# A change to a kernel

A Trainium2 kernel in Tile. Each change is traced through the code before it is run; then its result is given, and at the end why.

## The inputs

From the reference program:

~~~python
kernel_name = 'mk_gnn_preln_d1_gnn_r8_1a2732'
def setup_inputs(seed: int=0):
    np.random.seed(seed)
    _w = jnp.asarray
    def _rec_inputs():
        import jax
        import jax.numpy as jnp
        _gk = jax.random.key(seed)
        x = -0.0001394 + 0.9999 * jax.random.normal(jax.random.fold_in(_gk, 1), (6250, 768), jnp.float32)
        src = jax.random.randint(jax.random.fold_in(_gk, 2), (100000,), 0, 6250, jnp.int32)
        dst = jax.random.randint(jax.random.fold_in(_gk, 3), (100000,), 0, 6250, jnp.int32)
        _o = jnp.argsort(dst, stable=True)
        src = src[_o]
        dst = dst[_o]
        return (x, src, dst)
    x, src, dst = _rec_inputs()
    def _L0_gnn_setup():
        import jax, jax.numpy as jnp
        import numpy as np
        N = 6250
        E = 200000
        IN_DIM = 768
        HID = 256
        OUT_DIM = 768
        HEADS = 4
        NEG_SLOPE = 0.2
        def gat_conv(x, src, dst, W, a_src, a_dst, bias, heads):
            n = x.shape[0]
            h = (x @ W).reshape(n, heads, -1)
            alpha_s = (h * a_src[None]).sum(-1)
            alpha_d = (h * a_dst[None]).sum(-1)
            e = jax.nn.leaky_relu(alpha_s[src] + alpha_d[dst], NEG_SLOPE)
            m = jax.ops.segment_max(e, dst, num_segments=n)
            e = jnp.exp(e - m[dst])
            denom = jax.ops.segment_sum(e, dst, num_segments=n)
            alpha = e / (denom[dst] + 1e-16)
            out = jax.ops.segment_sum(h[src] * alpha[:, :, None], dst, num_segments=n)
            return out.reshape(n, -1) + bias
        key = jax.random.key(seed)
        ks = jax.random.split(key, 12)
        C1 = HID // HEADS
        x = jax.random.normal(ks[0], (N, IN_DIM), dtype=jnp.float32)
        edge_index = jax.random.randint(ks[1], (2, E), 0, N, dtype=jnp.int64)
        sc = lambda f: 1.0 / np.sqrt(f)
        W1 = jax.random.normal(ks[2], (IN_DIM, HEADS * C1), jnp.float32) * sc(IN_DIM)
        a_src1 = jax.random.normal(ks[3], (HEADS, C1), jnp.float32) * sc(C1)
        a_dst1 = jax.random.normal(ks[4], (HEADS, C1), jnp.float32) * sc(C1)
        b1 = jnp.zeros((HEADS * C1,), jnp.float32)
        W2 = jax.random.normal(ks[5], (HID, HID), jnp.float32) * sc(HID)
        a_src2 = jax.random.normal(ks[6], (1, HID), jnp.float32) * sc(HID)
        a_dst2 = jax.random.normal(ks[7], (1, HID), jnp.float32) * sc(HID)
        b2 = jnp.zeros((HID,), jnp.float32)
        Wm1 = jax.random.normal(ks[8], (HID, HID), jnp.float32) * sc(HID)
        bm1 = jnp.zeros((HID,), jnp.float32)
        Wm2 = jax.random.normal(ks[9], (HID, OUT_DIM), jnp.float32) * sc(HID)
        bm2 = jnp.zeros((OUT_DIM,), jnp.float32)
        return {'x': x, 'edge_index': edge_index, 'W1': W1, 'a_src1': a_src1, 'a_dst1': a_dst1, 'b1': b1, 'W2': W2, 'a_src2': a_src2, 'a_dst2': a_dst2, 'b2': b2, 'Wm1': Wm1, 'bm1': bm1, 'Wm2': Wm2, 'bm2': bm2}
    _L0_gnn_all = _L0_gnn_setup()
    _L0_gnn_in = {k: v for k, v in _L0_gnn_all.items() if k in ('W1', 'a_src1', 'a_dst1', 'b1', 'W2', 'a_src2', 'a_dst2', 'b2', 'Wm1', 'bm1', 'Wm2', 'bm2')}
    del _L0_gnn_all
    return {'x': x, 'src': src, 'dst': dst, 'L0_gnn_W1': _L0_gnn_in['W1'], 'L0_gnn_a_src1': _L0_gnn_in['a_src1'], 'L0_gnn_a_dst1': _L0_gnn_in['a_dst1'], 'L0_gnn_b1': _L0_gnn_in['b1'], 'L0_gnn_W2': _L0_gnn_in['W2'], 'L0_gnn_a_src2': _L0_gnn_in['a_src2'], 'L0_gnn_a_dst2': _L0_gnn_in['a_dst2'], 'L0_gnn_b2': _L0_gnn_in['b2'], 'L0_gnn_Wm1': _L0_gnn_in['Wm1'], 'L0_gnn_bm1': _L0_gnn_in['bm1'], 'L0_gnn_Wm2': _L0_gnn_in['Wm2'], 'L0_gnn_bm2': _L0_gnn_in['bm2']}
~~~

## The kernel

This version passes the check below. Parts that the changes do not touch are left out, as marked.

~~~python
from contextlib import ExitStack
from types import SimpleNamespace
import concourse.bass as bass
import concourse.tile as tile
from concourse import mybir
from concourse.bass import ds
from concourse.masks import make_identity
from concourse._compat import with_exitstack
F32 = mybir.dt.float32
BF16 = mybir.dt.bfloat16
I32 = mybir.dt.int32
AF = mybir.ActivationFunctionType
ALU = mybir.AluOpType
AX = mybir.AxisListType
P = 128
N = 6250
E = 100000
IN_DIM = 768
HID = 256
OUT_DIM = 768
SLOPE = 0.2
EPS = 1e-5
BIG = 1e30
NT = -(-N // P)
NQ = 4 * NT
TPG = 4
NG = NQ
LEAD = 0
EP = NG * TPG * P
NET = NG * TPG
FIRST = LEAD // P
LAST = -(-(LEAD + E) // P)
NU = NG // 2
AHEAD = 8
PAD_DST = 1 << 20
LIMIT = 20.0
TPC = 8
CH = P * TPC
NCH = EP // CH
SOON = [NT - m for m in (3, 10, 23, 22, 11, 15, 23, 17, 8, 24, 18, 11, 24, 19, 12, 20, 15, 21, 16, 18, 16, 14, 13, 6, 9, 6, 7, 5, 4, 2)]
SOON_GROUP = [11, 17, 23, 29, 36, 42, 48, 54, 60, 66, 72, 79, 85, 91, 97, 103, 109, 115, 121, 128, 134, 140, 146, 152, 158, 164, 171, 177, 183, 189]
SOON_AT = {2 * g + 1: i for i, g in enumerate(SOON_GROUP)}
SOON_FROM, SOON_FIRST, SOON_AWAY = min(SOON), 12, {43: 1, 44: 2, 45: 2, 46: 2, 47: 3, 48: 2}
BARE = 9
SCORES_AT = {4: (0, 1), 5: (2,), 6: (3,), 7: (4,), 8: (5,)}
PART = 8
TURNED = frozenset({0, 1, *range(26, 31), 32, 34, 36, 38, 40, 41, 43, 44, 46, 47})
SHORT = NG - 28
NEXT = [NT - m for m in (8, 7, 7, 6, 6, 5, 5, 4, 4, 3)]
# ... lines 50 to 59 stand in the diff
    n = -(-(NT - there) // PART)
    cuts = [there + (NT - there) * k // n for k in range(n + 1)]
    return list(zip(cuts, cuts[1:]))
SOON_DOES = {}
for i, at in enumerate(SOON_GROUP):
    todo = [(2 * i + t, k) for t in range(2) for k in range(len(portions(SOON[i])))]
    for j, (k, part) in enumerate(todo):
        g = at - 1 - len(todo) + j
        SOON_DOES.setdefault(g - 1, []).append(("hits", k, part))
        SOON_DOES.setdefault(g, []).append(("missing", k, part))
        if part == len(portions(SOON[i])) - 1:
            SOON_DOES.setdefault(g + 1, []).append(("out", k, part))
            SOON_DOES.setdefault(at, []).append(("whole", k, part))
    SOON_DOES.setdefault(max(at - 5 - len(todo), 0), []).append(("sources", i, 0))
SOON_ORDER = ("whole", "out", "missing", "hits", "sources")
UP_AT = {4 * u + 11: u for u in range(NU - 16)}
UP_AT.update(zip((338, 341, 344, 348, 351, 355, 358, 362, 366, 370, 373, 377, 380, 384), range(NU - 16, NU - 2)))
STEPS_AT = {t: [8 * t + 19 + k for k in (1, 2, 5, 8, 11, 14)] for t in range(NT - 2)}
STEPS_AT.update({NT - 10: [332, 333, 336, 339, 342, 344], NT - 9: [339, 340, 343, 345, 348, 351],
                 NT - 8: [345, 346, 349, 352, 355, 358], NT - 7: [352, 353, 356, 359, 361, 364],
                 NT - 6: [359, 360, 362, 365, 368, 371], NT - 5: [367, 368, 370, 373, 375, 378],
                 NT - 4: [374, 375, 377, 379, 381, 383], NT - 3: [381, 382, 383, 384, 385, 386]})
@with_exitstack
def kernel_body(
    ctx: ExitStack,
    tc: tile.TileContext,
    x: bass.AP,
    xT: bass.AP,
    src_cols: bass.AP,
    dst_cols: bass.AP,
    dst_rows: bass.AP,
    src_rows: bass.AP,
    W1: bass.AP,
    a1: bass.AP,
    b1: bass.AP,
    W2: bass.AP,
    W2T: bass.AP,
    A2: bass.AP,
    b2: bass.AP,
    Wm1: bass.AP,
    bm1: bass.AP,
    Wm2: bass.AP,
    bm2: bass.AP,
    out: bass.AP,
):
    nc = tc.nc
    KI = IN_DIM // P
    KH = HID // P
    def pool(name, bufs, **kw):
        return ctx.enter_context(tc.tile_pool(name=name, bufs=bufs, **kw))
    const = pool("const", 1)
    dram = pool("dram", 1, space=bass.MemoryType.DRAM)
    edges_stack = ExitStack()
    ps = edges_stack.enter_context(tc.tile_pool(name="ps", bufs=2, space=bass.MemoryType.PSUM))
    def bcast(src, n, off=0):
        return bass.AP(tensor=src.tensor, offset=src.offset + off, ap=[[0, P], [1, n]])
    nc.scalar.preload_act_table_set("natural_log_exp_and_others")
    ident = const.tile([P, P], F32, name="ident")
    make_identity(nc, ident)
    iota = const.tile([P, P], F32, name="iota")
    nc.gpsimd.iota(iota, pattern=[[1, P]], base=0, channel_multiplier=0,
                   allow_small_or_imprecise_dtypes=True)
    pidx = const.tile([P, 1], F32, name="pidx")
    nc.gpsimd.iota(pidx, pattern=[[0, 1]], base=0, channel_multiplier=1,
                   allow_small_or_imprecise_dtypes=True)
    nid = const.tile([P, NT], F32, name="nid")
    nc.gpsimd.iota(nid, pattern=[[P, NT]], base=0, channel_multiplier=1,
                   allow_small_or_imprecise_dtypes=True)
    wbase = const.tile([P, NU, 2 * TPG], F32, name="wbase")
    nc.gpsimd.iota(wbase, pattern=[[64, NU], [0, 2 * TPG]], base=-32, channel_multiplier=0,
                   allow_small_or_imprecise_dtypes=True)
    both_ps = ps.tile([P, 4 * P], F32, name="iota_ps", bufs=1)
    iota_ps, nid_ps = both_ps[:, :P], both_ps[:, P:P + NT]
    eps_c = const.tile([P, 1], F32, name="eps_c")
    nc.vector.memset(eps_c, EPS)
    less = const.tile([P, 1], F32, name="less")
    nc.gpsimd.iota(less, pattern=[[0, 1]], base=0, channel_multiplier=-1,
                   allow_small_or_imprecise_dtypes=True)
    idle = const.tile([P, 4 * P], BF16, name="idle")
    nc.vector.memset(idle, 0.0)
    ones_c = const.tile([P, 1], F32, name="ones_c")
    nc.vector.memset(ones_c, 1.0)
    keep = const.tile([P, 2], F32, name="keep")
    nc.vector.memset(keep, 1.0)
    for k, q in ((0, 1), (0, 2), (1, 3), (1, 0)):
        nc.vector.memset(keep[32 * q:32 * q + 32, k:k + 1], 0.0)
    src_i = const.tile([P, NET], I32, name="src_i")
    dst_f = const.tile([P, NET], F32, name="dst_f")
    dst_i = const.tile([P, NET], I32, name="dcol")
    dcol = dst_i.bitcast(F32)
    dmod_d = dram.tile([NCH, CH], BF16, name="dmod_d")
    flags = const.tile([P, 4], F32, name="flags")
    heads = {1: 4, 2: 1}
    RW = {1: 4 * (HID // 4 + 1), 2: HID + 2}
    TW = {1: RW[1] + 9, 2: RW[2] + 5}
    table, sd = {}, {}
    for layer, H in heads.items():
        table[layer] = dram.tile([NT * P, TW[layer]], F32, name=f"table{layer}")
        sd[layer] = const.tile([P, NT, 2 * H], F32, name=f"sd{layer}")
    def with_scores(ps, wp, W, WT, A, K, H, name):
        loaded = weights_in(wp, WT, A, K, H, name)
        w = wp.tile([P, K, HID + 2 * H], F32, name=name)
        nc.sync.dma_start(w[:, :, :HID], W.rearrange("(k p) f -> p k f", p=P))
        scores_in(ps, w, *loaded, K, H)
        return w
    def weights_in(wp, WT, A, K, H, name):
        a = wp.tile([P, KH, 2 * H], F32, name=f"{name}a")
        nc.scalar.dma_start(a, A.rearrange("(j p) h -> p j h", p=P))
        wt = wp.tile([P, KH, K * P], F32, name=f"{name}T")
        nc.sync.dma_start(wt, WT.rearrange("(j p) f -> p j f", p=P))
        return wt, a
    def scores_in(ps, w, wt, a, K, H, tag="e", bufs=None):
        nc.vector.tensor_copy(w[:, :, HID:], scores(ps, wt, a, K, H, tag, bufs))
    def scores(ps, wt, a, K, H, tag, bufs):
        p = ps.tile([P, K, 2 * H], F32, name="aps", tag=tag, **({"bufs": bufs} if bufs else {}))
        for k in range(K):
            for j in range(KH):
                nc.tensor.matmul(p[:, k], wt[:, j, k * P:(k + 1) * P], a[:, j],
                                 start=(j == 0), stop=(j == KH - 1))
        return p
    def in_parts(eng, parts, f, a, b):
        eng.tensor_copy(parts[0], f)
        eng.tensor_sub(a, f, parts[0])
        eng.tensor_copy(parts[1], a)
        eng.tensor_sub(b, a, parts[1])
        eng.tensor_copy(parts[2], b)
    def runs(n):
        return [(a, b) for a, b in ((0, n // 16 * 16), (n // 16 * 16, n)) if a < b]
    def load_x(xp, i):
        n = min(P, N - i * P)
        t = xp.tile([P, IN_DIM], F32, name="xt", tag="xt")
        if n < P:
            nc.vector.memset(t, 0.0)
        for a, b in runs(n):
            nc.sync.dma_start(t[a:b], x[i * P + a:i * P + b])
        return t, n
    def powers(e1, e2, s):
        nc.scalar.activation(e1, s, AF.Exp)
        nc.scalar.activation(e2, s, AF.Exp, scale=SLOPE)
    def heads_row(row):
# ... lines 200 to 217 stand in the diff
        each_places(each_src)
        for layer in bT:
            with nc.allow_non_contiguous_dma(reason="256 numbers"):
                nc.sync.dma_start(bT[layer], {1: b1, 2: b2}[layer].rearrange("(k p) -> p k", p=P))
            yield
        b = ones.tile([P, OUT_DIM // P], F32, name="b")
        with nc.allow_non_contiguous_dma(reason="768 numbers"):
            nc.sync.dma_start(b, bm2.rearrange("(p k) -> p k", p=P))
        yield
        drm = ones.tile([NCH, CH], BF16, name="drm")
        nc.scalar.activation(dst_f, dst_i, AF.Copy)
        yield
        for d, to in ((dst_i, dcol), (dri, drm)):
            nc.vector.tensor_scalar(d, d, PAD_DST | P - 1, None, ALU.bitwise_and)
            yield
            nc.scalar.activation(to, d, AF.Copy)
            yield
        nc.sync.dma_start(dmod_d, drm)
        bp = ones.tile([P, 3, OUT_DIM // P], BF16, name="bp")
        rest = ones.tile([P, 2, OUT_DIM // P], F32, name="brest")
        in_parts(nc.vector, [bp[:, k] for k in range(3)], b, rest[:, 0], rest[:, 1])
        yield
        with nc.allow_non_contiguous_dma(reason="768 numbers"):
            nc.sync.dma_start(bm2_d.rearrange("s (p k) -> p s k", p=P), bp)
    bT = {layer: const.tile([P, KH], F32, name=f"bT{layer}") for layer in (1, 2)}
    gp = edges_stack.enter_context(tc.tile_pool(name="gathered", bufs=21))
    keptp = edges_stack.enter_context(tc.tile_pool(name="kept", bufs=1))
    kept = [keptp.tile([P, TW[1]], F32, name=f"kept{t}") for t in range(NT)]
    bm2_d = dram.tile([3, OUT_DIM], BF16, name="bm2_d")
    def rows_in(layer, skip=0):
        for _ in range(skip):
            gp.tile([P, 2, max(TW.values())], F32, name="G")
        return gp.tile([P, 2, max(TW.values())], F32, name="G")[:, :, :TW[layer]]
    soon_i = const.tile([P, len(SOON), 2], I32, name="soon_i")
    soon_ok = const.tile([P, len(SOON), 2], F32, name="soon_ok")
    soon_d = dram.tile([len(SOON), P, 2 * TW[1]], F32, name="soon_d")
    at_first = []
    soon_G, soon_of, soon_p, soon_hit, soon_m = {}, {}, {}, {}, {}
    soon_pair = {i: pair for pair, i in SOON_AT.items()}
    renewed = set()
    def soon_places(i):
        of = src_i[:, 2 * soon_pair[i]:2 * soon_pair[i] + 2]
        nc.vector.tensor_scalar(soon_ok[:, i], of, float(SOON[i] * P), None, ALU.is_lt)
        nc.vector.tensor_tensor(soon_i[:, i], of, soon_ok[:, i], ALU.mult)
    def soon_rows(there, firstp):
        for i in range(len(SOON)):
            if SOON[i] == there:
                if len(at_first) < SOON_FIRST:
                    soon_G[i] = firstp.tile([P, 2, TW[1]], F32, name="soon_G")
                    at_first.append(i)
                else:
                    soon_G[i] = rows_in(1)
                for t in range(2):
                    nc.gpsimd.indirect_dma_start(
                        out=soon_G[i][:, t], out_offset=None, in_=table[1][:there * P],
                        in_offset=bass.IndirectOffsetOnAxis(ap=soon_i[:, i, t:t + 1], axis=0))
    def soon_away(n):
        for i in list(soon_G)[:n]:
            nc.sync.dma_start(soon_d[i], soon_G.pop(i).rearrange("p t c -> p (t c)"))
    def soon_back(i, skip):
        G = rows_in(1, skip)
        nc.sync.dma_start(G.rearrange("p t c -> p (t c)"), soon_d[i])
        return G
    def soon_sources(pool, i):
        soon_of[i] = pool.tile([P, 2 * P], I32, name="soon_of", bufs=3)
        nc.sync.dma_start(soon_of[i], bcast(src_rows, 2 * P, 2 * P * soon_pair[i]))
    def soon_hits(pool, k, part):
        i, t = divmod(k, 2)
        a, b = portions(SOON[i])[part]
        soon_hit[k, part] = pool.tile([P, PART, P], F32, name="soon_hit", bufs=3)
        nc.vector.tensor_tensor(
            soon_hit[k, part][:, :b - a],
            soon_of[i][:, t * P:(t + 1) * P].unsqueeze(1).to_broadcast([P, b - a, P]),
            nid_ps[:, a:b].unsqueeze(2).to_broadcast([P, b - a, P]), ALU.is_equal)
    def soon_missing(k, part):
        there, hit = SOON[k // 2], soon_hit.pop((k, part))
        a, b = portions(there)[part]
        if part == 0:
            soon_p[k] = ps.tile([P, TW[1]], F32, name="missing1", tag="missing", bufs=1)
        assert not any(T in renewed for T in range(a, b)), (k, part)
        for T in range(a, b):
            nc.tensor.matmul(soon_p[k], hit[:, T - a], kept[T], start=(T == there),
                             stop=(T == NT - 1))
    def soon_out(pool, k):
        soon_m[k] = pool.tile([P, TW[1]], F32, name="soon_m", bufs=3)
        nc.scalar.activation(soon_m[k], soon_p.pop(k), AF.Copy)
    def soon_whole(G, k):
        i, t = divmod(k, 2)
        row = G[soon_pair[i]][:, t]
# ... lines 307 to 312 stand in the diff
    def each_sources(pool):
        each_src = pool.tile([32 + EACH, EACH_SLOTS * EACH_ROWS], I32, name="each_src")
        for i, g in enumerate(EACH_GROUP):
            for p in (i, 32 + i):
                nc.sync.dma_start(each_src[p:p + 1, :2 * P], src_rows[2 * g:2 * g + 1])
        return each_src
    def each_places(each_src):
        for layer, at in each_at.items():
            r = slice(32 * layer - 32, 32 * layer - 32 + EACH)
            for rows, to in ((at[:, :2 * P // EACH_ROWS], each_src[r, :2 * P // EACH_ROWS * EACH_ROWS]),
                             (at[:, 2 * P // EACH_ROWS:], each_src[r, 2 * P // EACH_ROWS * EACH_ROWS:2 * P])):
                k = to.shape[1] // rows.shape[1] if rows.shape[1] else 0
                if k:
                    nc.vector.tensor_scalar(rows[:, :, :k], to.rearrange("p (s n) -> p s n", n=k),
                                            float(TW[layer]), None, ALU.mult)
    def each_rows(layer, g, half):
        W = TW[layer]
        for i, at in enumerate(EACH_GROUP):
            s = g - (at - 1 - EACH_SLOTS)
            if not 0 <= s < EACH_SLOTS:
                continue
            n = min(EACH_ROWS, 2 * P - s * EACH_ROWS)
            if half == 0:
                if s == 0:
                    each_G[i] = eachp.tile([P, 2, max(TW.values())], F32, name="each_G")[:, :, :W]
                regs = [nc.sync.alloc_register(f"each_{layer}_{i}_{s}_{j}")
                        for j in range(EACH_LOAD)]
                nc.sync.load(regs, each_at[layer][i:i + 1, s, :len(regs)])
                each_regs[i] = regs
            flat = table[layer].rearrange("n w -> (n w)").unsqueeze(0)
            for j in range(half * (n // 2), n if half else n // 2):
                t, p = divmod(s * EACH_ROWS + j, P)
                place = nc.sync.snap(each_regs[i][j], donate=True, min_val=0, max_val=(NT * P - 1) * W)
                nc.sync.dma_start(each_G[i][p:p + 1, t], flat[:, ds(place, W)])
    next_i = const.tile([P, len(NEXT), 2], I32, name="next_i")
    next_ok = const.tile([P, len(NEXT), 2], F32, name="next_ok")
    next_d = dram.tile([len(NEXT), P, 2, TW[2]], F32, name="next_d")
    next_G, next_of, next_p, next_hit, next_m = {}, {}, {}, {}, {}
    next_pair = {i: pair for pair, i in NEXT_AT.items()}
    def next_places(i):
        of = src_i[:, 2 * next_pair[i]:2 * next_pair[i] + 2]
        nc.vector.tensor_scalar(next_ok[:, i], of, float(NEXT[i] * P), None, ALU.is_lt)
        nc.vector.tensor_tensor(next_i[:, i], of, next_ok[:, i], ALU.mult)
    def next_rows():
        for i, there in enumerate(NEXT):
            next_G[i] = rows_in(2)
            for t in range(2):
                nc.gpsimd.indirect_dma_start(
                    out=next_G[i][:, t], out_offset=None, in_=table[2][:there * P],
                    in_offset=bass.IndirectOffsetOnAxis(ap=next_i[:, i, t:t + 1], axis=0))
    def next_away():
        for i in range(len(NEXT)):
            nc.sync.dma_start(next_d[i], next_G.pop(i))
    def next_back(i, skip):
        G = rows_in(2, skip)
        nc.sync.dma_start(G, next_d[i])
        return G
    def next_sources(pool, i):
        next_of[i] = pool.tile([P, 2 * P], I32, name="next_of", bufs=1)
        nc.sync.dma_start(next_of[i], bcast(src_rows, 2 * P, 2 * P * next_pair[i]))
    def next_hits(pool, i, t):
        m = NT - NEXT[i]
        next_hit[i, t] = pool.tile([P, NT - NEXT_FROM, P], F32, name="next_hit", bufs=2)
        nc.vector.tensor_tensor(
            next_hit[i, t][:, :m],
            next_of[i][:, t * P:(t + 1) * P].unsqueeze(1).to_broadcast([P, m, P]),
            nid_ps[:, NEXT[i]:].unsqueeze(2).to_broadcast([P, m, P]), ALU.is_equal)
    def next_missing(i, t):
        there, hit = NEXT[i], next_hit.pop((i, t))
        next_p[i, t] = ps.tile([P, TW[2]], F32, name="missing2", tag="missing", bufs=1)
        for T in range(there, NT):
            nc.tensor.matmul(next_p[i, t], hit[:, T - there], kept[T][:, :TW[2]], start=(T == there),
                             stop=(T == NT - 1))
    def next_out(pool, i, t):
        next_m[i, t] = pool.tile([P, TW[2]], F32, name="next_m", bufs=2)
        nc.scalar.activation(next_m[i, t], next_p.pop((i, t)), AF.Copy)
    def next_whole(G, i, t):
        row = G[next_pair[i]][:, t]
        nc.vector.scalar_tensor_tensor(row, row, next_ok[:, i, t:t + 1], next_m.pop((i, t)),
                                       ALU.mult, ALU.add)
# ... lines 393 to 408 left out
    with tc.tile_pool(name="w1p", bufs=1) as wp, tc.tile_pool(name="x1", bufs=6) as xp, \
            tc.tile_pool(name="wk1", bufs=3) as wk, \
            tc.tile_pool(name="first", bufs=SOON_FIRST) as firstp, ExitStack() as passing:
        halfp = passing.enter_context(tc.tile_pool(name="half", bufs=2))
        ones = []
        xs, xTs, means, cents, rs = {}, {}, {}, {}, {}
        def fetch_x(i):
            xs[i], _ = load_x(xp, i)
# ... lines 417 to 498 left out
        def warm(n):
            for _ in range(n):
# ... lines 501 to 514 left out
        pieces = edge_places(ones)
# ... lines 516 to 522 left out
        for i in range(NT):
# ... lines 524 to 556 left out
            if i == 2 * BARE - 1:
                passing.close()
                ones.append(passing.enter_context(tc.tile_pool(name="once", bufs=1)))
# ... lines 560 to 574 left out
    def prepare(wk, layer, H):
        win = wk.tile([P, NG + 4, 3 * H], BF16, name="win")
        own = wk.tile([P, NT, H], F32, name="own")
        with tc.tile_pool(name=f"prep{layer}", bufs=1) as tmp:
# ... lines 579 to 615 left out
    def rest(n):
        k = 0
        while k < (1 if at_end else n):
            k += 1
            yield 1
# ... lines 621 to 629 left out
    def layer_edges(layer, H, node, pre, matched, pre_pool):
        C = HID // H
        with tc.tile_pool(name=f"eg{layer}", bufs=6) as eg, \
                tc.tile_pool(name=f"hw{layer}", bufs=8 if layer == 1 else 14) as hwp, \
                tc.tile_pool(name=f"sum{layer}", bufs=4) as sums, \
                tc.tile_pool(name=f"sm{layer}", bufs=4) as sm:
# ... lines 636 to 687 left out
            def ranges(t):
                for u in (2 * t, 2 * t + 1):
                    a, b = both(u)
                    yield u, u % 2 * 8, a, b
# ... lines 692 to 700 left out
            def met(t):
                (_, _, a, _), (_, at, _, b) = ranges(t)
# ... lines 703 to 781 left out
            def advance(g, half=0):
# ... lines 783 to 791 left out
                for _ in range(2 if NG - 4 <= g < NG - 2 else 1):
# ... lines 793 to 822 left out
            def last_pairs():
                idle_ps = ps.tile([P, 4 * P], F32, name="idle_ps", tag="parts", bufs=1)
                def stay_warm(n):
                    for _ in range(n):
# ... lines 827 to 931 left out
    with tc.tile_pool(name="w2p", bufs=1) as wp, tc.tile_pool(name="wk2", bufs=2) as wk:
# ... lines 933 to 935 left out
        class Node1:
# ... lines 937 to 948 left out
            def steps(self, t, sum_, most=None, last=None):
                C = HID // 4
                if most is None:
                    if not at_end:
                        yield from rest(10 if t < NT - 5 else 2)
# ... lines 954 to 964 left out
                yield from rest(4)
# ... lines 966 to 969 left out
                yield from rest(4)
# ... lines 971 to 977 left out
        with tc.tile_pool(name="pre1", bufs=1) as pre:
# ... lines 979 to 981 left out
    with tc.tile_pool(name="wmp", bufs=1) as wp, tc.tile_pool(name="x3", bufs=4) as xp, \
            tc.tile_pool(name="wk3", bufs=2) as wk, tc.tile_pool(name="pre2", bufs=1) as pre:
# ... lines 984 to 990 left out
        bad_i = const.tile([1, 1], I32, name="bad_i")
# ... lines 992 to 1024 left out
        class Node2:
# ... lines 1026 to 1031 left out
            def prefetch(self, t):
                for i in (t - 1, t) if t == NT - 2 else (t - 1,) if 0 < t < NT - 2 else ():
                    self.fetch(i)
                if t == 3:
                    with tc.tile_pool(name="ok", bufs=1) as ok:
# ... lines 1037 to 1047 left out
            def steps(self, t, sum_, most=None, last=None):
# ... lines 1049 to 1056 left out
                yield 1
# ... lines 1058 to 1063 left out
                yield 1
# ... lines 1065 to 1069 left out
                yield 1
# ... lines 1071 to 1090 left out
                if t == NT - 2:
                    yield 1
                for j in range(KH):
                    product(y_ps, 0, j)
                yield 1
# ... lines 1096 to 1098 left out
                if t == NT - 2:
                    yield 1
                product(y_ps, 1, 1)
                yield 1
# ... lines 1103 to 1109 left out
def general(ctx, tc, v):
# ... lines 1111 to 1116 left out
    with ExitStack() as own:
        def pool(name, bufs, **kw):
            return own.enter_context(tc.tile_pool(name=name, bufs=bufs, **kw))
# ... lines 1120 to 1133 left out
        dstf_d = gdram.tile([NCH, CH], F32, name="dstf_d")
        ends = keepp.tile([P, 2], F32, name="ends")
        with tc.tile_pool(name="gonce", bufs=1) as ones:
            dri = ones.tile([NCH, CH], I32, name="gdri")
            nc.sync.dma_start(dri, v["dst_rows"])
            drf = ones.tile([NCH, CH], F32, name="gdrf")
            nc.vector.tensor_copy(drf, dri)
            nc.sync.dma_start(dstf_d, drf)
            nc.vector.tensor_reduce(ends[:NCH, 0:1], drf, AX.X, ALU.min)
            far = ones.tile([NCH, CH], F32, name="gfar")
            nc.vector.tensor_scalar(far, drf, float(N), -float(PAD_DST), ALU.is_ge, ALU.mult)
            real = ones.tile([NCH, CH], F32, name="greal")
            nc.vector.tensor_add(real, drf, far)
            nc.vector.tensor_reduce(ends[:NCH, 1:2], real, AX.X, ALU.max)
        ends_i = keepp.tile([P, 2], I32, name="ends_i")
        nc.vector.tensor_copy(ends_i[:NCH], ends[:NCH])
        ends_t = keepp.tile([P, 2], I32, name="ends_t")
        nc.vector.tensor_scalar(ends_t[:NCH], ends_i[:NCH], 7, None, ALU.arith_shift_right)
        lohi_d = gdram.tile([NCH, 2], I32, name="lohi_d")
        nc.sync.dma_start(lohi_d, ends_t[:NCH])
        lohi = keepp.tile([1, NCH, 2], I32, name="lohi")
        nc.sync.dma_start(lohi, bass.AP(tensor=lohi_d.tensor, offset=lohi_d.offset,
                                        ap=[[0, 1], [2, NCH], [1, 2]]))
# ... lines 1157 to 1171 left out
        def chunk(layer, H, c, b):
            C = HID // H
            idx = sm.tile([P, TPC], I32, name="idx")
            nc.sync.dma_start(idx, v["src_cols"][:, ds(c * TPC, TPC)])
            di = sm.tile([P, TPC], I32, name="di")
            nc.sync.dma_start(di, v["dst_cols"][:, ds(c * TPC, TPC)])
# ... lines 1178 to 1201 left out
            drow = wk.tile([P, CH], F32, name="drow", tag="drow")
            nc.scalar.dma_start(drow, bcast(dstf_d[ds(c, 1)], CH))
# ... lines 1204 to 1209 left out
            mask = wk.tile([P, 2, CH], F32, name="mask", tag="mask")
            pen = wk.tile([P, 2, CH], BF16, name="pen", tag="pen")
# ... lines 1212 to 1218 left out
            junk = wk.tile([P, CH], F32, name="junk", tag="junk")
            for h in range(H):
                S = wk.tile([P, CH], F32, name="S", tag="S")
                nc.sync.dma_start(S, bcast(s_d, CH, h * CH))
# ... lines 1223 to 1278 left out
        def edges(layer, H):
            with tc.For_i(0, NCH) as c:
# ... lines 1281 to 1348 left out
def kernel(**inputs):
# ... lines 1350 to 1364 left out
    arrays = {
# ... lines 1366 to 1369 left out
        "dst_cols": np.ascontiguousarray(dst.reshape(-1, P).T),
        "dst_rows": dst.reshape(NCH, CH),
# ... lines 1372 to 1383 left out
    args.append(nc.dram_tensor("out_0", (N, OUT_DIM), F32, kind="ExternalOutput").ap())
# ... lines 1385 to 1388 left out
~~~

## The check

Each version is built for the chip and then run in the instruction-level simulator with its race detector on. The run must end, and the outputs must be finite and agree with the reference within bounds. A version can fail by a data race, a semaphore race, a deadlock, NaN or inf, wrong values, a read of memory that it has not written, or a refusal by the build. The simulator fills memory that was never written with NaN and refuses most reads of bytes that still belong to an earlier tile. Tile gives a tile its slot at its first write; tiles of one tag take their slots in the order in which the code first writes them, while other ready work may be reordered; a deadlock over slots is found when the kernel is built. The race detector takes semaphore waits and drains, with what follows from them, as order. Queue order serves between TensorE's matmuls and transposes, except in the row-tile case below; on another engine it does not order a compute instruction's write after an earlier compute instruction's read, whatever the distance. It also counts as data races, when nothing orders them, two engines on one PSUM bank and 32-partition quadrant, reads included; two matmuls from different row tiles of one tiling mode into one bank and quadrant; and two Pool instructions in which different Q7 cores both read or both write the same 16 partitions, the cores being counted from each operand's start partition. A wait on an engine's compute instruction covers its earlier compute instructions. Most reads of SBUF or PSUM bytes last written under another tensor's name are refused, padding included.

## Change 1, to the kernel above

~~~diff
--- before.py
+++ after.py
@@ -50,10 +50,10 @@
 NEXT_GROUP = [16 * i + 11 for i in range(len(NEXT))]
 NEXT_AT = {2 * g + 1: i for i, g in enumerate(NEXT_GROUP)}
 NEXT_FROM = min(NEXT)
-EACH_GROUP = [68, 130, 191]
+EACH_GROUP = [44, 87, 130, 172]
 EACH = len(EACH_GROUP)
 EACH_AT = {2 * g: i for i, g in enumerate(EACH_GROUP)}
-EACH_ROWS = 4
+EACH_ROWS = 6
 EACH_SLOTS = -(-2 * P // EACH_ROWS)
 EACH_LOAD = 4 if EACH_ROWS <= 4 else 8
 def portions(there):
@@ -200,18 +200,20 @@
         return row[:, :RW[1]].rearrange("p (h c) -> p h c", h=4)
     def edge_places(ones):
         nc.sync.dma_start(src_i, src_cols)
+        for _ in range(4):
+            yield
+        nc.sync.dma_start(dst_i, dst_cols)
         yield
         soonest = sorted(range(len(SOON)), key=SOON.__getitem__)
         for i in range(0, len(SOON), 2):
+            if i == 12:
+                ones, = ones
+                dri = ones.tile([NCH, CH], I32, name="dri")
+                nc.sync.dma_start(dri, dst_rows)
+                yield
             for k in soonest[i:i + 2]:
                 soon_places(k)
             yield
-        ones, = ones
-        dri = ones.tile([NCH, CH], I32, name="dri")
-        nc.sync.dma_start(dst_i, dst_cols)
-        yield
-        nc.sync.dma_start(dri, dst_rows)
-        yield
         each_src = each_sources(ones)
         yield
         yield
@@ -307,6 +309,7 @@
         nc.vector.scalar_tensor_tensor(row, row, soon_ok[:, i, t:t + 1], soon_m.pop(k),
                                        ALU.mult, ALU.add)
     each_both = const.tile([32 + EACH, EACH_SLOTS, EACH_LOAD], I32, name="each_at")
+    nc.gpsimd.memset(each_both, 0)
     each_at = {1: each_both[:EACH], 2: each_both[32:]}
     eachp = edges_stack.enter_context(tc.tile_pool(name="each", bufs=2))
     each_G, each_regs = {}, {}
~~~

### Trace

1. The diff, hunk by hunk.
- Hunk 1: `EACH_GROUP` goes from 3 to 4 groups (`EACH` = 4), `EACH_ROWS` from 4 to 6. `EACH_SLOTS` goes from 64 to ceil(256/6) = 43, `EACH_LOAD` from 4 to 8. It touches `each_both`, `each_src`, `EACH_AT`, the sync registers and the tag `each_G` (`bufs=2`).
- Hunk 2: in `edge_places`, the `dst_i` load moves forward behind four yields; `ones, = ones` and the `dri` load move into the `soonest` loop at `i == 12`.
- Hunk 3: a Pool `memset` of `each_both` to 0 is added.

2. Shapes. `each_both` is [36, 43, 8] int32, 1376 bytes a partition against 64·4·4 = 1024 before. `each_src` is [36, 258]. `each_at[1]` is partitions 0..3, `each_at[2]` partitions 32..35. Growth is small; no space sum is needed.

3. `each_sources`: for i = 0..3 the DMAs write `each_src[p:p + 1, :2 * P]` at p = i and 32 + i, columns 0..255, from `src_rows[2 * g:2 * g + 1]` with rows 88, 174, 260, 344. `soon_sources` addresses `src_rows` at `2 * P * pair`, so a row holds 256 entries and there are NET/2 = 392 rows; 344 lies inside. Columns 256 and 257 are never written.

4. `each_places`: are columns 256, 257 read? `2 * P // EACH_ROWS` = 42. First part: `rows` = `at[:, :42]`, `to` = columns 0..251, k = 252 // 42 = 6, writing `[:, :42, :6]`. Second part: `rows` = `at[:, 42:]`, one slot, `to` = columns 252..255, k = 4, writing `[:, 42, :4]`. The read ends at `2 * P`, so the unwritten columns are left alone. In the old version the second part had zero slots and was skipped by `if k`; it now runs, with input and output both [4, 1, 4]. Input and output start on the same partition, 0 or 32.

5. `each_rows` loads `each_at[layer][i:i + 1, s, :len(regs)]` with 8 registers. `each_places` leaves entries 6, 7 of each slot, and 4..7 of slot 42, unwritten. Are they read unwritten? `nc.gpsimd.memset(each_both, 0)` writes all 36 partitions under the name `each_at`, before `each_places` in program order, and Tile orders the VectorE writes and the sync load behind it. The padding holds 0. Registers 6 and 7 are never snapped, since j < n ≤ 6.

6. Ahead of the memset on Pool are the iotas into `iota`, `pidx`, `nid`, `wbase`, `less` and what `make_identity` issues. The race rule counts cores from each operand's start partition. The memset starts at partition 0, so cores 0, 1, 2 serve partitions 0-15, 16-31, 32-35; the printed iotas cover full tiles from partition 0, giving the same core to the same partitions. The later indirect DMAs also start at partition 0. The Trainium skill, GPSIMD Engine Reference, lists `memset` among Pool operations, and the tile is in SBUF. No two cores meet on one group of 16 partitions.

7. Row coverage of `each_G[i]`. s = g − (at − 44). For s = 0: n = 6, half 0 takes j = 0..2, half 1 takes j = 3..5, rows 0..5. For s = 21: rows 126..131, `divmod` gives (0,126), (0,127), (1,0)..(1,3). For s = 42: n = min(6, 256 − 252) = 4, j = 0..1 and 2..3, rows 252..255, that is t = 1, p = 124..127, from the entries written in step 4. Entry (s, j) holds source 6s + j times `TW[layer]`, matching row 6s + j. All 256 rows are written once. The largest product, 6249·269 = 1,680,981, is below 2^24 and so exact.

8. Windows in g. at = 44: 0..42. at = 87: 43..85. at = 130: 86..128. at = 172: 128..170. The old windows were 3..66, 65..128, 126..189. The first now starts at g = 0; a call of `each_rows` with g = 0 and half 0 is needed to allocate `each_G[0]`. The caller is in lines left out and is not judged here. The last group, 172, is below `SHORT` = 168 + 4 only loosely: 172 > 168, and the old 191 was past `SHORT` too, so pair 344 is no new case.

9. Slots of `each_G`, two of them. Tile 0 is used at group 44; tile 1 is first written at g = 43 into slot 2; tile 2 at g = 86 needs tile 0's slot, read near group 44; tile 3 at g = 128 needs tile 1's, read near 87. Layer 2's tile 0 needs the slot of layer 1's tile 2, read near 130. Every reader precedes the writer that waits for it by 40 groups or more, so no slot cycle forms.

10. Pairs. `EACH_AT` = {88, 174, 260, 344}, all even; `SOON_AT` and `NEXT_AT` keys are odd. No pair is claimed twice. One more pair bypasses `rows_in`, which changes the rotation of `G` slots; Tile assigns those, and the `skip` arguments come from lines left out.

11. Registers. Overlap occurs only at g = 128, where i = 2 (s = 42) and i = 3 (s = 0) each load 8: 16 loaded in all, against 8 before. Per call 2 or 4 registers are loaded and not donated. The Trainium skill does not say how many sync registers exist. The existing expression `4 if EACH_ROWS <= 4 else 8` provides for this width, but whether the build accepts it is not decided by a printed line.

12. Generator timing. Counting resumptions: old, 1 for `src_i`, 15 for the loop, and `ones, = ones` on the 17th. New, the first four end at the four yields, the 5th loads `dst_i`, the 6th to 11th run i = 0..10, and `ones, = ones` falls on the 12th. `ones` is filled at tile `2 * BARE - 1` = 17, so the 12th resumption must come later than that; the pacing is left out. Total yields rise by three, from 16 + 2 to 5 + 16 before `each_sources`.

13. `soon_places` now comes later: loop trip i = 0 on resumption 6 instead of 2, trips from i = 12 one further. The smallest `SOON` is 49 − 24 = 25, twice, then 26. `soon_rows(there)` reads `soon_i[:, i]` and `table[1][:there * P]`, so not before tile 25 is stored. If places were traced after their gather, the read would be of unwritten memory; the order of `soonest` puts the earliest first, and the deciding pacing is not printed. `dst_i` and `dri` are each loaded before their readers `dst_f` and the `bitwise_and`, which stay after the loop.

14. Weighing. The printed lines show no certain fault. The riskiest new access is the 8-wide register load of `each_at`, closed by `nc.gpsimd.memset(each_both, 0)`. What remains possible is a build refusal over registers or over the earlier unpacking of `ones`, then an early read of `soon_i`; none follows from a printed line. The forecast is a pass.

Verdict before the run: it passes the check (chance of passing: 66 in 100).

### Result

The version passed the check. It also gave the right result on a Trainium2 chip.

## Why change 1 passed

A near version read memory that it had not written, or went out of bounds:

~~~text
RuntimeError: Attempt to read data for sbuf tensor each_at_162 (id: 75) accessed memory that's partially uninitialized
~~~

From that version to this one:

~~~diff
--- before.py
+++ after.py
@@ -201,16 +201,18 @@
     def edge_places(ones):
         nc.sync.dma_start(src_i, src_cols)
+        for _ in range(4):
+            yield
+        nc.sync.dma_start(dst_i, dst_cols)
         yield
         soonest = sorted(range(len(SOON)), key=SOON.__getitem__)
         for i in range(0, len(SOON), 2):
+            if i == 12:
+                ones, = ones
+                dri = ones.tile([NCH, CH], I32, name="dri")
+                nc.sync.dma_start(dri, dst_rows)
+                yield
             for k in soonest[i:i + 2]:
                 soon_places(k)
             yield
-        ones, = ones
-        dri = ones.tile([NCH, CH], I32, name="dri")
-        nc.sync.dma_start(dst_i, dst_cols)
-        yield
-        nc.sync.dma_start(dri, dst_rows)
-        yield
         each_src = each_sources(ones)
         yield
@@ -308,4 +310,5 @@
                                        ALU.mult, ALU.add)
     each_both = const.tile([32 + EACH, EACH_SLOTS, EACH_LOAD], I32, name="each_at")
+    nc.gpsimd.memset(each_both, 0)
     each_at = {1: each_both[:EACH], 2: each_both[32:]}
     eachp = edges_stack.enter_context(tc.tile_pool(name="each", bufs=2))
~~~

The weakest place is the register load in `each_rows`: `nc.sync.load(regs, each_at[layer][i:i + 1, s, :len(regs)])`. With `EACH_ROWS = 6`, `EACH_LOAD` becomes 8, so every load reads 8 entries of a slot. `each_places` writes only `rows[:, :, :k]`: k = 252 // 42 = 6 for slots 0..41 and k = 4 for slot 42. Entries 6, 7 of slots 0..41 and 4..7 of slot 42 get no value from it.

The rule comes from the check and the message: most reads of SBUF that cover bytes never written are refused, even if the values go unused. `nc.gpsimd.memset(each_both, 0)` writes the whole [36, 43, 8] tile under the name `each_at` before `each_places` and before any load, so every byte read is written. The near version lacks that line and stopped on `each_at_162`, "partially uninitialized". The message does not name the instruction; the only printed read of `each_at` is this load, which covers unwritten entries from s = 0 on. The other hunk between the two versions moves loads and yields in `edge_places` and writes no further entry of `each_at`, so the memset is the line that removes this fault.

The kernel before the change has the same load without a memset. There `EACH_ROWS` and `EACH_LOAD` were both 4, and 64 slots of 4 entries were all written. The padded registers are never snapped, since j < n ≤ 6; no chip run of the near version is shown.

The trace in hindsight. Step 5 decided it: it counted the entries left unwritten and closed the 8-wide load with the memset. Step 8 is false in "172, is below `SHORT` = 168 + 4": `SHORT` = NG − 28 = 196 − 28 = 168, and 172 lies above it. Step 13 is one off in "not before tile 25 is stored": with `there` = 25, `table[1][:there * P]` covers tiles 0 to 24, so counted from 0 the last tile needed is 24. Steps 8, 10, 12 and 13 left the caller, the `skip` arguments and the pacing of `pieces` to lines left out; step 11 left the register count open. The pass settles these: the build accepted 8 registers per load, `ones, = ones` found its pool, and no read of `soon_i` came before its write.

To carry over. When a change makes a load width differ from the number of entries a producer fills per slot, compare the range read with the range written, including the short last slot, and find the line that writes the padding under the same tensor name.
